# A change to a kernel

A Trainium2 kernel in raw Bass. Each change is traced through the code before it is run; then its result is given, and at the end why.

## The inputs

From the reference program:

~~~python
kernel_name = 'mk_metaformer_d1_conv_nhwc128_6bc11f'
~~~

The reference program's inputs, by name, type and shape:

~~~text
x: float32 [16, 128, 128, 128]
L0_conv_Wf: float32 [128, 128]
L0_conv_bf: float32 [128]
L0_conv_Wi: float32 [128, 128]
L0_conv_bi: float32 [128]
L0_conv_Wd: float32 [128, 128]
L0_conv_bd: float32 [128]
L0_conv_A_real: float32 [64, 7, 7]
L0_conv_A_imag: float32 [64, 7, 7]
L0_conv_B_real: float32 [64, 7, 7]
L0_conv_B_imag: float32 [64, 7, 7]
L0_ffn_W: float32 [128, 128]
L0_ffn_V: float32 [128, 128]
L0_ffn_gamma: float32 [128]
L0_ffn_beta: float32 [128]
~~~

## The kernel

This version passes the check below. Parts that the changes do not touch are left out, as marked.

~~~python
from contextlib import ExitStack
import concourse.bass as bass
from concourse import mybir
F32 = mybir.dt.float32
BF16 = mybir.dt.bfloat16
I32 = mybir.dt.int32
ALU = mybir.AluOpType
ACT = mybir.ActivationFunctionType
AX = mybir.AxisListType
LN1_EPS = 1e-6
LN2_EPS = 1e-5
BN_EPS = 1e-5
# ... lines 13 to 15 left out
WARM_BLOCKS = 2
STEP_BLOCK = 8
START_TOL = 2.0 ** -19
CHAIN = [(name, part) for names, parts in (
    (["b_straight", "b_cross"], [0]), (["b_straight", "b_cross"], [1]),
    (["softplus"], [0, 1]), (["gain"], [0, 1]), (["trace1"], [0, 1]), (["det1"], [0, 1]),
    (["inp"], [0, 1]), (["a_straight", "a_cross"], [0]), (["inp"], [2, 3]), (["a_straight", "a_cross"], [1]),
# ... lines 23 to 28 left out
def metaformer(nc, x, gate_w, gate_b, taps, dft, row_pick, ident_in, ffn_w, ffn_v, gamma, beta, out):
    NB, ROWS, P, C = x.shape
    H = C // 2
    T = ROWS * P
    HB = NB // 2
    NGRP = NB // 4
    L = T // CHUNKS
    SB = STEP_BLOCK
    BLOCKS = L // SB
    COLS = CHUNKS * NB
    HALF = COLS // 2
    NTOK = NB * T
    TILES = CHUNKS
    assert NB * SB == P and C == P and ROWS % 2 == 0 and BLOCKS % 4 == 0 and BLOCKS >= 8 and TILES % 8 == 0
    def chain_at(r, name, part):
        return r * len(CHAIN) + (CHAIN.index((name, part)) + 1)
    def square_at(r, name, half):
        return r * (2 * len(SQUARES)) + (2 * SQUARES.index(name) + half + 1)
    x1_dram = nc.dram_tensor("x1_dram", [T, NB, C], F32, kind="Internal").ap()
    with ExitStack() as whole:
        def sem(name):
            return whole.enter_context(nc.semaphore(name))
# ... lines 51 to 57 left out
        with ExitStack() as ctx:
            def sb(name, shape, dt=F32):
                return ctx.enter_context(nc.sbuf_tensor(name, shape, dt))
            def pb(name, shape):
                return ctx.enter_context(nc.psum_tensor(name, shape, F32))
            X = [sb(f"x_row{i}", [P, NB, C]) for i in range(3)]
            XN = sb("xn", [P, NB, C])
            XNT = sb("xn_t", [P, NB, P])
            FGS = [sb(f"forget{i}", [P, NB, C]) for i in range(2)]
            IGS = [sb(f"in_gate{i}", [P, NB, C]) for i in range(2)]
            SP = sb("soft", [P, NB, C])
            RL = sb("soft_relu", [P, NB, C])
            PAS = [sb(f"prod_a{i}", [P, NB, C]) for i in range(2)]
            PBuf = sb("prod_b", [P, NB, C])
            VV = sb("inp_vec", [P, NB, C])
            LNX = sb("ln_x1", [P, NB, C + 2])
            FSUM, FPROD, TR1, DT1, HS1, DT2, TR2, TR4, HS2, DT4, HS4, NN = [
                sb(n, [P, NB, H]) for n in ("forget_sum", "forget_prod", "trace1", "det1", "half1", "det2", "trace2",
                                            "trace4", "half2", "det4", "half4", "n_coef")]
# ... lines 77 to 91 stand in the diff
            bias_rest = sb("bias_rest", [P, 3 * C])
            bias_part = sb("bias_part", [P, 3 * C], BF16)
            bias_rows = sb("bias_rows", [P, 3 * C], BF16)
            pick = sb("row_pick", [P, 3])
            ones_bf = sb("ones_bf", [P, P], BF16)
            psT = pb("ps_turn", [P, 4, P])
            psG = pb("ps_gate", [P, 4, 512])
            psA = [pb(f"ps_add{i}", [P, 4, P]) for i in range(2)]
            psM = pb("ps_gram", [P, 512])
            setup = sem("setup")
            x_loaded = sem("x_loaded")
            dft_loaded = sem("dft_loaded")
            x1_stored = sem("x1_stored")
            stats1_ready = sem("stats1_ready")
# ... lines 106 to 111 stand in the diff
            coef_step = sem("coef_step")
            xn_ready = sem("xn_ready")
            xn_turned = sem("xn_turned")
            xnt_ready = sem("xnt_ready")
            gate_sums = sem("gate_sums")
            gate_read = sem("gate_read")
            soft_exp = sem("soft_exp")
            soft_ready = sem("soft_ready")
            chain = sem("chain")
            squares = sem("squares")
            bx_sums = sem("bx_sums")
            ah_sums = sem("ah_sums")
            x1_sums = sem("x1_sums")
            x1_copied = sem("x1_copied")
            lnx_ready = sem("lnx_ready")
# ... lines 127 to 132 stand in the diff
            SETUP_STEPS = 9
            block = ctx.enter_context(nc.Block())
            def rows(eng, row):
                row(-1, 5)
                row(0, 0)
                row(1, 1)
                turns = (ROWS - 5) // 6
                with eng.Fori(0, turns) as i:
                    for m in range(2, 8):
                        row(6 * i + m, m % 6)
                for r in range(6 * turns + 2, ROWS + 1):
                    row(r, r % 6)
            def fixed(r):
                return isinstance(r, int)
            def from_row(r, first):
                return not fixed(r) or r >= first
            def has_next(r):
                return not fixed(r) or r + 1 < ROWS
            def has_chain(r):
                return not fixed(r) or 0 <= r < ROWS
            def has_last(r):
                return from_row(r, 1)
# ... lines 155 to 159 left out
            def _(sp):
                for dst, src in ((ident[:, :], ident_in), (wg[:, :], gate_w), (taps_sb[:, :], taps),
                                 (pick[:, :], row_pick), (bias_all[:, :], gate_b.partition_broadcast(P))):
                    sp.dma_start(dst, src).then_inc(setup_loaded, 16)
                x_rows = x.rearrange("b r w c -> r w b c")
                x1_rows = x1_dram.rearrange("(r w) b c -> r w b c", w=P)
                def load(r, buf):
# ... lines 167 to 169 left out
                    sp.dma_start(E[:, :], dft[bass.ds(r, 1)].rearrange("o k w -> k (o w)")).then_inc(dft_loaded, 16)
                def row(r, m):
                    if fixed(r) and r < 0:
                        load(0, X[0])
                        sp.wait_ge(x_loaded, 32)
                        sp.wait_ge(coef_sums, 1)
                        load(1, X[1])
                        return
                    if has_last(r):
                        sp.wait_ge(x1_copied, NGRP * r)
# ... lines 180 to 182 left out
                    if not fixed(r) or r + 2 < ROWS:
                        sp.wait_ge(coef_sums, r + 2)
                        sp.sem_inc(sync_step, 1)
                        if has_last(r):
# ... lines 187 to 190 left out
                        load(r + 2, x_of(m, 2))
                rows(sp, row)
                sp.wait_ge(x1_stored, 16 * ROWS)
            @block.tensor
            def _(pe):
                pe.wait_ge(setup, SETUP_STEPS)
                pe.wait_ge(setup_loaded, 16 * 5)
                nc.tensor.matmul(psM[:, 0:C + 1], LNX[:, 0, 0:C], LNX[:, 0, 0:C + 1], start=True, stop=False)
                def add_up(bank, g, *terms):
                    for t in terms:
                        last = nc.tensor.matmul(psA[bank][:, :, :], ident[:, :], four(t, g), start=t is terms[0], stop=t is terms[-1])
                    return last
                def row(r, m):
                    PA = PAS[m % 2]
                    if has_next(r):
# ... lines 206 to 212 stand in the diff
                                pe.wait_ge(chain, chain_at(r - 1, "fah", g + 2))
                            else:
                                pe.wait_ge(x1_copied, NGRP * (r - 1) + g - 1)
                            pe.wait_ge(chain, chain_at(r - 1, "scalar_part", g // 2))
                            add_up(g % 2, g, x_of(m, -1), PAS[(m + 1) % 2], VV).then_inc(x1_sums, 1)
                    def bx(g):
                        if g >= 2:
                            pe.wait_ge(chain, chain_at(r, "inp", g - 2))
                        elif has_last(r):
                            pe.wait_ge(x1_copied, NGRP * (r - 1) + g + 3)
                        pe.wait_ge(chain, chain_at(r, "b_cross", g // 2))
                        add_up(g % 2, g, PA, PBuf).then_inc(bx_sums, 1)
                    def ah(g):
                        pe.wait_ge(chain, chain_at(r, "inp", g + 2) if g < 2 else chain_at(r, "fah", g - 2))
                        pe.wait_ge(chain, chain_at(r, "a_cross", g // 2))
                        add_up(g % 2, g, PA, PBuf).then_inc(ah_sums, 1)
                    def add_gram(half):
                        pe.wait_ge(lnx_ready, 2 * (r - 1) + half + 1)
                        for b in range(half * HB, (half + 1) * HB):
                            last = nc.tensor.matmul(psM[:, 0:C + 1], LNX[:, b, 0:C], LNX[:, b, 0:C + 1], start=False,
                                                    stop=fixed(r) and r == ROWS and b == NB - 1)
                        last.then_inc(gram_added, 1)
                    def gates(g):
                        if not has_next(r):
                            return
                        pe.wait_ge(xnt_ready, NGRP * (r + 1) + g + 1)
                        if from_row(r, 0) or g >= 1:
                            pe.wait_ge(gate_read, NGRP * (r + 1) + g)
# ... lines 241 to 244 left out
                    if has_chain(r):
                        bx(0)
                        bx(1)
                    if has_next(r):
                        for g in range(NGRP):
                            pe.wait_ge(xn_ready, NGRP * (r + 1) + g + 1)
                            if g == 0:
                                pe.wait_ge(coef_raw, r + 2)
                            else:
                                pe.wait_ge(xnt_ready, NGRP * (r + 1) + g)
                            for b in range(4):
                                last = nc.tensor.transpose(psT[:, b, :], XN[:, 4 * g + b, :], ident[:, :])
                            last.then_inc(xn_turned, 1)
                            if g < 2 and has_chain(r):
# ... lines 259 to 261 left out
                    elif has_chain(r):
                        bx(2)
                        bx(3)
                    if has_chain(r):
                        ah(0)
                        ah(1)
                        ah(2)
                        ah(3)
                    gates(1)
                    if has_last(r):
                        add_gram(0)
                    gates(2)
                    if has_last(r):
                        add_gram(1)
                    gates(3)
# ... lines 277 to 285 stand in the diff
                        n[0] += 1
# ... lines 287 to 357 stand in the diff
                act.wait_ge(setup, SETUP_STEPS)
                def halves(buf, h):
                    return buf[:, h * HB:(h + 1) * HB, :]
                def row(r, m):
                    def square(name, dst, src, after, bias=0.0):
                        for h in range(2):
                            act.wait_ge(chain, chain_at(r, after, h))
                            nc.scalar.activation(halves(dst, h), halves(src, h), ACT.Square, bias=bias).then_inc(squares, 1)
                    def gates(g):
                        if not has_next(r):
                            return
                        act.wait_ge(gate_sums, NGRP * (r + 1) + g + 1)
                        if g == 0 and has_last(r):
                            act.wait_ge(forget_pairs, r)
                        nc.scalar.activation(four(FGS[(m + 1) % 2], g), psG[:, :, 0:C], ACT.Sigmoid)
# ... lines 373 to 378 stand in the diff
                                                        bias=nmr1[:, b:b + 1], scale=rstd1[:, b:b + 1])
                        last.then_inc(xn_ready, 1)
                    def lnx(first):
                        for b in range(first, first + HB):
                            last = nc.scalar.activation(LNX[:, b, 0:C], x_of(m, -1)[:, b, :], ACT.Identity,
                                                        bias=nmr2[:, b:b + 1], scale=rstd2[:, b:b + 1])
                        last.then_inc(lnx_ready, 1)
                    def xnt(g):
                        act.wait_ge(xn_turned, NGRP * (r + 1) + g + 1)
                        nc.scalar.activation(four(XNT, g), psT[:, :, :], ACT.Identity).then_inc(xnt_ready, 1)
                    if has_next(r):
# ... lines 390 to 401 stand in the diff
                        xn(0)
                        xn(1)
                        xnt(0)
                        xn(2)
                        xnt(1)
                    if has_chain(r):
                        square("trace1_sq", TR2, TR1, "trace1")
                        square("det2", DT2, DT1, "det1")
                    if has_next(r):
                        xn(3)
                        xnt(2)
# ... lines 413 to 418 stand in the diff
                    if has_chain(r):
                        square("trace2_half_sq", HS2, TR2, "trace2", 0.5)
                        square("trace4_half_sq", HS4, TR4, "trace4", 0.5)
                    if has_next(r):
                        act.wait_ge(mag_ready, r + 2)
                        nc.scalar.activation(sig[:, :], mag[:, :], ACT.Sigmoid).then_inc(mag_sig, 1)
                    if has_last(r):
                        act.wait_ge(norm2_ready, r)
                        if from_row(r, 2):
                            act.wait_ge(gram_added, 2 * (r - 1))
                        lnx(0)
                    gates(1)
                    if has_last(r):
                        lnx(HB)
                    gates(2)
                    if has_chain(r):
                        for h in range(2):
                            act.wait_ge(chain, chain_at(r, "n1", h))
                            nc.scalar.activation(halves(AC, h), halves(NN, h), ACT.Identity, scale=-1.0, bias=1.0).then_inc(squares, 1)
                    gates(3)
                    if has_next(r):
                        act.wait_ge(gate_read, NGRP * (r + 2))
                        for h in range(2):
                            nc.scalar.activation(halves(SP, h), halves(SP, h), ACT.Exp, scale=-1.0).then_inc(soft_exp, 1)
                        for h in range(2):
                            act.wait_ge(soft_exp, 2 * (r + 1) + h + 1)
                            nc.scalar.activation(halves(SP, h), halves(SP, h), ACT.Ln, bias=1.0).then_inc(soft_ready, 1)
                rows(act, row)
            @block.vector
            def _(v):
                done = [0]
                def step(ins):
                    done[0] += 1
                    ins.then_inc(setup, 1)
                    v.wait_ge(setup, done[0])
                V = nc.vector
# ... lines 455 to 461 stand in the diff
                V.memset(minus_one[:, :], -1.0)
                V.memset(ones_bf[:, :], 1.0)
# ... lines 464 to 470 stand in the diff
                V.tensor_tensor(bias_rest[:, :], bias_all[:, :], bias_part[:, :], ALU.subtract)
                step(V.tensor_scalar(bias_rows[:, :], bias_part[:, :], pick[:, 0:1], None, ALU.mult))
                step(V.tensor_copy(bias_part[:, :], bias_rest[:, :]))
                step(V.tensor_tensor(bias_rest[:, :], bias_rest[:, :], bias_part[:, :], ALU.subtract))
                step(V.scalar_tensor_tensor(bias_rows[:, :], bias_part[:, :], pick[:, 1:2], bias_rows[:, :], ALU.mult, ALU.add))
                step(V.tensor_copy(bias_part[:, :], bias_rest[:, :]))
                step(V.scalar_tensor_tensor(bias_rows[:, :], bias_part[:, :], pick[:, 2:3], bias_rows[:, :], ALU.mult, ALU.add))
                def full(buf, h):
                    return buf[:, h * HB:(h + 1) * HB, :].rearrange("p b (k c) -> p b k c", k=2)
                def crossed(buf, h):
                    return full(buf, h)[:, :, ::-1, :]
                def pair(buf, h):
                    return buf[:, h * HB:(h + 1) * HB, :]
                def both(buf, h):
                    return pair(buf, h).unsqueeze(2).broadcast_to([P, HB, 2, H])
                STT, TT = V.scalar_tensor_tensor, V.tensor_tensor
                M, A, S = ALU.mult, ALU.add, ALU.subtract
                def row(r, m):
                    q, FG, IG, PA = coef[m % 2], FGS[m % 2], IGS[m % 2], PAS[m % 2]
                    order = iter(CHAIN)
                    def cf(k):
                        return q[:, k, :].unsqueeze(1).broadcast_to([P, HB, H])
                    def cf2(k, same):
                        a = q[:, k:k + 1, :].broadcast_to([P, 2, H]) if same else q[:, k:k + 2, :]
                        return a.unsqueeze(1).broadcast_to([P, HB, 2, H])
                    def at(name, make, parts=(0, 1), needs=None, square=None, sums=None):
                        for p in parts:
                            assert next(order) == (name, p)
                            if needs:
                                v.wait_ge(chain, chain_at(r, needs, p // 2 if sums else p))
                            if square:
                                v.wait_ge(squares, square_at(r, square, p))
                            if sums:
                                v.wait_ge(sums, NGRP * r + p + 1)
                            make(p).then_inc(chain, 1)
                    if has_chain(r):
                        v.wait_ge(coef_ready, r + 1)
                        v.wait_ge(xn_ready, NGRP * (r + 1))
                        for h in range(2):
                            at("b_straight", lambda h: TT(full(PA, h), full(XN, h), cf2(4, True), M), [h])
                            at("b_cross", lambda h: TT(full(PBuf, h), crossed(XN, h), cf2(5, False), M), [h])
                    if has_next(r):
                        v.wait_ge(x_loaded, 32 * (r + 2))
                        if from_row(r, 0):
                            v.wait_ge(norm1_ready, r + 1)
                        for b in range(NB):
                            last = V.bn_stats(stats1[:, b, :], x_of(m, 1)[:, b, :])
                        last.then_inc(stats1_ready, 1)
                    if has_chain(r):
# ... lines 520 to 522 left out
                        v.wait_ge(forget_pairs, r + 1)
                        at("trace1", lambda h: TT(pair(TR1, h), pair(FSUM, h), cf(0), M))
                        at("det1", lambda h: TT(pair(DT1, h), pair(FPROD, h), cf(3), M))
                    inp = lambda g: TT(four(VV, g), psA[g % 2][:, :, :], four(IG, g), M)
                    fah = lambda g: TT(four(PA, g), psA[g % 2][:, :, :], four(FG, g), M)
                    a_straight = lambda h: TT(full(PA, h), full(VV, h), cf2(0, True), M)
                    a_cross = lambda h: TT(full(PBuf, h), crossed(VV, h), cf2(1, False), M)
                    if has_chain(r):
                        at("inp", inp, [0, 1], needs="gain", sums=bx_sums)
                        v.wait_ge(chain, chain_at(r, "inp", 1))
                        at("a_straight", a_straight, [0])
                        at("a_cross", a_cross, [0])
                    if has_last(r):
                        v.wait_ge(x1_copied, NGRP * r)
                        if from_row(r, 2):
                            v.wait_ge(norm2_ready, r - 1)
                        for b in range(NB):
                            last = V.bn_stats(stats2[:, b, :], x_of(m, -1)[:, b, :])
                        last.then_inc(stats2_ready, 1)
                    if not has_chain(r):
                        return
                    at("inp", inp, [2, 3], needs="gain", sums=bx_sums)
                    v.wait_ge(chain, chain_at(r, "inp", 3))
                    at("a_straight", a_straight, [1])
                    at("a_cross", a_cross, [1])
                    at("trace2", lambda h: STT(pair(TR2, h), pair(DT1, h), -2.0, pair(TR2, h), M, A), square="det2")
                    at("e1", lambda h: STT(pair(HS1, h), pair(HS1, h), -0.25, pair(DT1, h), A, S), square="trace1_half_sq")
                    at("fah", fah, [0, 1], sums=ah_sums)
# ... lines 551 to 556 left out
                    at("fah", fah, [2, 3], sums=ah_sums)
# ... lines 558 to 571 left out
        with ExitStack() as ctx:
            def sb(name, shape, dt=F32):
                return ctx.enter_context(nc.sbuf_tensor(name, shape, dt))
# ... lines 575 to 579 left out
            LNT = [sb(f"ln_t{i}", [P, CHUNKS, SB, NB]) for i in range(2)]
            Y = [sb(f"y_t{i}", [P, CHUNKS, SB, NB]) for i in range(2)]
            START = sb("start", [P, CHUNKS, NB])
            NEXT = sb("next_start", [P, CHUNKS, NB])
            stats = sb("stats_block", [P, TILES, 6])
            eps = sb("eps_wide", [P, TILES])
            inv_c = sb("inv_c2", [P, TILES])
            minus_half = sb("minus_half2", [P, TILES])
            msum, mdif, vsum, rstd, nmr = [sb(n + "2", [P, TILES]) for n in ("msum", "mdif", "vsum", "rstd", "nmr")]
# ... lines 589 to 597 left out
            GROUPS = TILES // 4
# ... lines 599 to 603 left out
            stats2 = sem("stats2")
            norm2_step = sem("norm2_step")
# ... lines 606 to 656 left out
            def _(sp):
# ... lines 658 to 661 left out
                def sweep(k):
                    def load(n, slot):
                        src = n + (BLOCKS - WARM_BLOCKS) if k is None else n
# ... lines 665 to 667 left out
                        for j in range(0, CHUNKS, 8):
                            sp.dma_start(XT[slot % 4][:, j:j + 8, :],
                                         blocks_v[bass.ds(src, 1), :, j:j + 8].rearrange("o p j c -> p (o j) c")).then_inc(x_block, 16)
# ... lines 671 to 679 left out
                    def store(n, slot):
                        for h in range(2):
# ... lines 682 to 684 left out
                            for t in range(SB):
                                sp.dma_start(out_v[bass.ds(n, 1), t, :, js, :].rearrange("o b j c -> (o b) j c"),
                                             OUT[h][t * NB:(t + 1) * NB, :, :]).then_inc(out_stored[h], 16)
# ... lines 688 to 696 left out
            def _(pool):
                TT, TS = nc.gpsimd.tensor_tensor, nc.gpsimd.tensor_scalar
                pool.wait_ge(fold, FOLD_VAR)
                TT(vec[:, 6:7], vec[:, 5:6], minus_half[:, 0:1], ALU.pow).then_inc(fold_pool, 1)
                def sweep(k):
                    def norm(n, slot):
                        q = q_of(k, n)
                        m = [0]
                        def then(ins):
                            m[0] += 1
                            ins.then_inc(norm2_step, 1)
                            pool.wait_ge(norm2_step, 7 * q + m[0])
                        pool.wait_ge(stats2, q + 1)
                        TT(msum[:, :], stats[:, :, 1], stats[:, :, 4], ALU.add)
                        TT(mdif[:, :], stats[:, :, 1], stats[:, :, 4], ALU.subtract)
                        then(TT(vsum[:, :], stats[:, :, 2], stats[:, :, 5], ALU.add))
                        then(TT(mdif[:, :], mdif[:, :], minus_half[:, :], ALU.mult))
                        TT(vsum[:, :], vsum[:, :], inv_c[:, :], ALU.mult)
                        then(TT(mdif[:, :], mdif[:, :], mdif[:, :], ALU.mult))
                        then(TT(vsum[:, :], vsum[:, :], mdif[:, :], ALU.add))
                        then(TT(vsum[:, :], vsum[:, :], eps[:, :], ALU.add))
                        if not (k is None and n == 0):
                            pool.wait_ge(ln_block, q)
                        then(TT(rstd[:, :], vsum[:, :], minus_half[:, :], ALU.pow))
                        then(TT(msum[:, :], msum[:, :], minus_half[:, :], ALU.mult))
                        TT(nmr[:, :], msum[:, :], rstd[:, :], ALU.mult).then_inc(norm2, 1)
# ... lines 723 to 733 left out
            def _(pe):
# ... lines 735 to 764 left out
                def sweep(k):
# ... lines 766 to 773 left out
                    def steps(n, slot):
# ... lines 775 to 777 left out
                        for t in range(SB):
                            for g in range(2):
# ... lines 780 to 783 left out
                                else:
                                    pe.wait_ge(y_ready[g], zcount(k, n, t))
                                    src = Y[slot % 2] if t else Y[(slot + 1) % 2]
                                    rhs = src[:, chunks(g), (t - 1) % SB, :]
# ... lines 788 to 813 left out
            def _(act):
                act.wait_ge(fold, FOLD_STEPS)
                def copy_in(k, n, slot, g):
                    at = GROUPS * q_of(k, n) + g
                    act.wait_ge(ln_turned, at + 1)
                    nc.scalar.activation(LNT[slot % 2][:, 4 * g:4 * g + 4].rearrange("p j t b -> p j (t b)"), psI[g % 2][:, :, :],
                                         ACT.Identity).then_inc(lnt_copied, 1)
                def sweep(k):
# ... lines 822 to 824 left out
                    def steps(n, slot):
# ... lines 826 to 832 left out
                        for t in range(SB):
                            for g in range(2):
                                act.wait_ge(z_ready[g], zcount(k, n, t) + 1)
                                nc.scalar.activation(Y[slot % 2][:, chunks(g), t, :], psZ[g][t % 2][:, 0:HALF].rearrange("p (j b) -> p j b", b=NB),
# ... lines 837 to 844 left out
            def _(v):
                V = nc.vector
                TT, STT = V.tensor_tensor, V.scalar_tensor_tensor
                done = [0]
                def step(ins):
                    done[0] += 1
                    ins.then_inc(fold, 1)
                    v.wait_ge(fold, done[0])
                    return done[0]
                V.memset(eps[:, :], LN2_EPS)
                V.memset(inv_c[:, :], 1.0 / C)
                V.memset(minus_half[:, :], -0.5)
# ... lines 857 to 865 left out
                assert step(TT(prod[:, :], psO[0][:, 0, 0:C], w_t[:, :], ALU.mult)) == FOLD_PROD
                v.wait_ge(fold_pe, 4)
                step(V.tensor_scalar(vec[:, 3:4], psO[1][:, 0, 0:1], 1.0 / NTOK, None, ALU.mult))
                step(TT(vec[:, 4:5], vec[:, 3:4], vec[:, 3:4], ALU.mult))
                v.wait_ge(fold_pe, 5)
                step(STT(vec[:, 5:6], psI[1][:, 0, 0:1], 1.0 / NTOK, vec[:, 4:5], ALU.mult, ALU.subtract))
                assert step(V.tensor_scalar(vec[:, 5:6], vec[:, 5:6], 0.0, BN_EPS, ALU.max, ALU.add)) == FOLD_VAR
                v.wait_ge(fold_pool, 1)
                step(TT(vec[:, 7:8], vec[:, 6:7], vec[:, 0:1], ALU.mult))
                step(TT(vec[:, 8:9], vec[:, 3:4], vec[:, 7:8], ALU.mult))
                step(TT(vec[:, 9:10], vec[:, 1:2], vec[:, 8:9], ALU.subtract))
                assert step(V.tensor_scalar(prod[:, :], w_sb[:, :], vec[:, 7:8], None, ALU.mult)) == FOLD_SCALED
                v.wait_ge(fold_pe, 6)
                assert step(V.tensor_copy(ws_t[:, :], psI[0][:, 0, :])) == FOLD_STEPS
                def sweep(k):
                    def statistics(n, slot):
# ... lines 882 to 885 left out
                        for j in range(TILES):
                            last = V.bn_stats(stats[:, j, :], XT[slot % 4][:, j, :])
                        last.then_inc(stats2, 1)
                    def normalise(n, slot):
# ... lines 890 to 893 left out
                        for j in range(TILES):
                            last = V.tensor_scalar(LN[:, j, :], XT[slot % 4][:, j, :], rstd[:, j:j + 1], nmr[:, j:j + 1], ALU.mult, ALU.add)
                        last.then_inc(ln_block, 1)
                    def add(n, slot, g):
                        at = GROUPS * (k * BLOCKS + n) + g
                        half = (2 * g) // GROUPS
                        v.wait_ge(y_turned, at + 1)
                        if g == half * (GROUPS // 2) and not (fixed(n) and n == 0):
                            v.wait_ge(out_stored[half], 16 * SB * (k * BLOCKS + n))
                        o = OUT[half][:, (4 * g) % (TILES // 2):(4 * g) % (TILES // 2) + 4, :]
                        TT(o, XT[slot % 4][:, 4 * g:4 * g + 4, :], psO[g % 2][:, :, :], ALU.add).then_inc(added, 1)
# ... lines 905 to 909 left out
                    def period(n, slot):
                        if not (fixed(n) and n + 2 >= n_blocks(k)):
                            statistics(n + 2, slot + 2)
                        if k is not None and not (fixed(n) and n == 0):
                            for g in range(GROUPS):
                                add(n - 1, slot + 3, g)
# ... lines 916 to 919 left out
                    if k is not None:
                        for g in range(GROUPS):
                            add(BLOCKS - 1, last_slot, g)
# ... lines 923 to 929 left out
                    TT(NEXT[:, 1:CHUNKS, :], end, START[:, 1:CHUNKS, :], ALU.subtract).then_inc(check_step, 1)
                    v.wait_ge(check_step, 2 * k + 1)
                    V.tensor_reduce(worst[:, 0:1], NEXT[:, 1:CHUNKS, :], AX.XY, ALU.max, apply_absolute_value=True).then_inc(check_step, 1)
                    V.tensor_copy(START[:, 1:CHUNKS, :], end).then_inc(start_set, 1)
                    v.wait_ge(worst_turned, k + 1)
                    V.tensor_reduce(worst[0:1, 1:2], psI[0][0:1, 0, :], AX.X, ALU.max).then_inc(worst_max, 1)
                    v.wait_ge(worst_max, k + 1)
                    V.tensor_scalar(flag[0:1, 0:1], worst[0:1, 1:2], START_TOL, None, ALU.is_gt).then_inc(flag_set, 1)
                sweeps(v, sweep)
_OUTS = [((16, 128, 128, 128), "float32")]
def _layouts(inputs):
    import numpy as np
    x = np.ascontiguousarray(inputs["x"])
    rows, width = x.shape[1], x.shape[2]
    a_re, a_im, b_re, b_im = [np.asarray(inputs[f"L0_conv_{n}"]) for n in ("A_real", "A_imag", "B_real", "B_imag")]
# ... lines 945 to 953 stand in the diff
    i, j = np.divmod(np.arange(n), k)
    v = np.arange(width)[None, None, :]
    turns = (u * (i[None, :, None] + pad) + v * (j[None, :, None] + pad)) % size
    dft = np.zeros((rows, 128, width), np.float32)
    dft[:, 0:n] = np.cos(2 * np.pi * turns / size)
    dft[:, 64:64 + n] = np.sin(2 * np.pi * turns / size)
    return {
        "x": x,
        "gate_w": np.concatenate([np.asarray(inputs[f"L0_conv_W{g}"]) for g in "fid"], 1),
        "gate_b": np.concatenate([np.asarray(inputs[f"L0_conv_b{g}"]) for g in "fid"]),
        "taps": taps,
        "dft": dft,
        "row_pick": np.eye(128, 3, dtype=np.float32),
        "ident": np.eye(128, dtype=np.float32),
        "ffn_w": np.ascontiguousarray(inputs["L0_ffn_W"]),
        "ffn_v": np.ascontiguousarray(inputs["L0_ffn_V"]),
        "gamma": np.asarray(inputs["L0_ffn_gamma"]).reshape(128, 1),
        "beta": np.asarray(inputs["L0_ffn_beta"]).reshape(128, 1),
# ... lines 972 to 990 left out
~~~

## The check

Each version is built for the chip and then run in the instruction-level simulator with its race detector on. The run must end, and the outputs must be finite and agree with the reference within bounds. A version can fail by a data race, a semaphore race, a deadlock, NaN or inf, wrong values, a read of memory that it has not written, or a refusal by the build. The simulator fills memory that was never written with NaN and refuses most reads of bytes that still belong to an earlier tile.

## Change 1, to the kernel above

~~~diff
--- before.py
+++ after.py
@@ -77,15 +77,18 @@
             KK, AC = DT4, TR4
             stats1 = sb("stats_x", [P, NB, 6])
             stats2 = sb("stats_x1", [P, NB, 6])
-            eps1, eps2, inv_c, minus_half = [sb(n, [P, NB]) for n in ("eps1", "eps2", "inv_c", "minus_half")]
-            msum, mdif, vsum, rstd1, nmr1, rstd2, nmr2 = [
-                sb(n, [P, NB]) for n in ("msum", "mdif", "vsum", "rstd_x", "nmr_x", "rstd_x1", "nmr_x1")]
+            eps1, eps2, inv_c = [sb(n, [P, NB]) for n in ("eps1", "eps2", "inv_c")]
+            msum, mdif, vsum, minus_half_var, log_var, guess, newton, rstd1, nmr1, rstd2, nmr2 = [
+                sb(n, [P, NB]) for n in ("msum", "mdif", "vsum", "minus_half_var", "log_var", "guess", "newton",
+                                         "rstd_x", "nmr_x", "rstd_x1", "nmr_x1")]
             E = sb("dft_row", [P, P])
-            taps_sb = sb("taps", [P, 4 * H])
-            raw = sb("coef_raw", [P, 4 * H])
+            taps_sb = sb("taps", [P, 5 * H])
+            raw = sb("coef_raw", [P, 2 * H])
             msq = sb("mag_sq", [P, 2 * H])
-            mag, mag2, sig, half_c, mag_eps, radius, minus_one = [
-                sb(n, [P, H]) for n in ("mag", "mag2", "mag_sig", "half_c", "mag_eps", "radius", "minus_one")]
+            mag, mag2, minus_half_mag2, log_mag2, mag_guess, mag_newton, inv_mag, scale, sig = [
+                sb(n, [P, H]) for n in ("mag", "mag2", "minus_half_mag2", "log_mag2", "mag_guess", "mag_newton", "inv_mag", "scale", "mag_sig")]
+            mag_eps, radius, minus_one, minus_half, three_half, two = [
+                sb(n, [P, H]) for n in ("mag_eps", "radius", "minus_one", "minus_half", "three_half", "two")]
             coef = [sb(f"coef{i}", [P, 7, H]) for i in range(2)]
             wg = sb("gate_w", [P, 3 * C])
             bias_all = sb("bias_all", [P, 3 * C])
@@ -106,6 +109,13 @@
             stats2_ready = sem("stats2_ready")
             norm1_step = sem("norm1_step")
             norm2_step = sem("norm2_step_x1")
+            var1_ready = sem("var1_ready")
+            var2_ready = sem("var2_ready")
+            log1_done = sem("log1_done")
+            log2_done = sem("log2_done")
+            log_mag_done = sem("log_mag_done")
+            guess1_ready = sem("guess1_ready")
+            guess2_ready = sem("guess2_ready")
             norm1_ready = sem("norm1_ready")
             norm2_ready = sem("norm2_ready")
             forget_pairs = sem("forget_pairs")
@@ -127,6 +137,8 @@
             gram_added = sem("gram_added")
             coef_sums = sem("coef_sums")
             coef_raw = sem("coef_raw")
+            mag2_ready = sem("mag2_ready")
+            mag_guess_ready = sem("mag_guess_ready")
             mag_ready = sem("mag_ready")
             mag_sig = sem("mag_sig")
             coef_ready = sem("coef_ready")
@@ -206,7 +218,7 @@
                         pe.wait_ge(dft_loaded, 16 * (r + 2))
                         if from_row(r, 0):
                             pe.wait_ge(xnt_ready, NGRP * (r + 1))
-                        nc.tensor.matmul(psT[:, 0:2, :], E[:, :], taps_sb[:, :], start=True, stop=True).then_inc(coef_sums, 1)
+                        nc.tensor.matmul(psT[:, :, :].rearrange("p a b -> p (a b)")[:, 0:5 * H], E[:, :], taps_sb[:, :], start=True, stop=True).then_inc(coef_sums, 1)
                     if has_last(r):
                         for g in range(4):
                             if g < 2:
@@ -277,9 +289,9 @@
                 rows(pe, row)
             @block.gpsimd
             def _(pool):
-                NORM_STEPS, COEF_STEPS = 7, 9
+                NORM_STEPS, COEF_STEPS = 8, 15
                 pool.wait_ge(setup, SETUP_STEPS)
-                TT, TS = nc.gpsimd.tensor_tensor, nc.gpsimd.tensor_scalar
+                TT = nc.gpsimd.tensor_tensor
                 def counted(count, base):
                     n = [0]
                     def then(ins):
@@ -287,71 +299,84 @@
                         ins.then_inc(count, 1)
                         pool.wait_ge(count, base + n[0])
                     return then
-                def moments(then, stats, eps, rstd, nmr, free):
+                def moments(then, stats, eps, var_ready, guess_ready, nth, rstd, nmr, free):
+                    half = minus_half[:, 0:NB]
                     TT(msum[:, :], stats[:, :, 1], stats[:, :, 4], ALU.add)
                     TT(mdif[:, :], stats[:, :, 1], stats[:, :, 4], ALU.subtract)
                     then(TT(vsum[:, :], stats[:, :, 2], stats[:, :, 5], ALU.add))
-                    then(TT(mdif[:, :], mdif[:, :], minus_half[:, :], ALU.mult))
+                    then(TT(mdif[:, :], mdif[:, :], half, ALU.mult))
                     TT(vsum[:, :], vsum[:, :], inv_c[:, :], ALU.mult)
                     then(TT(mdif[:, :], mdif[:, :], mdif[:, :], ALU.mult))
                     then(TT(vsum[:, :], vsum[:, :], mdif[:, :], ALU.add))
-                    then(TT(vsum[:, :], vsum[:, :], eps[:, :], ALU.add))
+                    TT(vsum[:, :], vsum[:, :], eps[:, :], ALU.add).then_inc(var_ready, 1)
+                    pool.wait_ge(var_ready, nth)
+                    TT(minus_half_var[:, :], vsum[:, :], half, ALU.mult)
+                    then(TT(msum[:, :], msum[:, :], half, ALU.mult))
+                    pool.wait_ge(guess_ready, nth)
+                    then(TT(newton[:, :], guess[:, :], guess[:, :], ALU.mult))
+                    then(TT(newton[:, :], newton[:, :], minus_half_var[:, :], ALU.mult))
+                    then(TT(newton[:, :], newton[:, :], three_half[:, 0:NB], ALU.add))
                     free()
-                    then(TT(rstd[:, :], vsum[:, :], minus_half[:, :], ALU.pow))
-                    then(TT(msum[:, :], msum[:, :], minus_half[:, :], ALU.mult))
+                    then(TT(rstd[:, :], newton[:, :], guess[:, :], ALU.mult))
                     return TT(nmr[:, :], msum[:, :], rstd[:, :], ALU.mult)
                 def row(r, m):
-                    def norm_x1():
-                        if not has_last(r):
-                            return
+                    q = coef[(m + 1) % 2]
+                    coef_then = counted(coef_step, COEF_STEPS * (r + 1))
+                    def pairs(dst, op):
+                        FG = FGS[m % 2]
+                        return TT(dst[:, :, :], FG[:, :, 0:H], FG[:, :, H:C], op)
+                    if has_chain(r):
+                        pool.wait_ge(gate_read, NGRP * (r + 1))
+                        if from_row(r, 1):
+                            pool.wait_ge(chain, chain_at(r - 1, "det1", 1))
+                        pairs(FPROD, ALU.mult)
+                    if has_next(r):
+                        pool.wait_ge(coef_raw, r + 2)
+                        coef_then(TT(msq[:, :], raw[:, :], raw[:, :], ALU.mult))
+                        coef_then(TT(mag2[:, :], msq[:, 0:H], msq[:, H:2 * H], ALU.add))
+                        TT(mag2[:, :], mag2[:, :], mag_eps[:, :], ALU.add).then_inc(mag2_ready, 1)
+                        pool.wait_ge(mag2_ready, r + 2)
+                        coef_then(TT(minus_half_mag2[:, :], mag2[:, :], minus_half[:, :], ALU.mult))
+                    if has_chain(r):
+                        pool.wait_ge(chain, chain_at(r, "b_cross", 1))
+                        pairs(FSUM, ALU.add).then_inc(forget_pairs, 1)
+                    if has_next(r):
+                        def free1():
+                            if from_row(r, 0):
+                                pool.wait_ge(xn_ready, NGRP * (r + 1))
+                        pool.wait_ge(stats1_ready, r + 2)
+                        moments(counted(norm1_step, NORM_STEPS * (r + 1)), stats1, eps1, var1_ready, guess1_ready, r + 2,
+                                rstd1, nmr1, free1).then_inc(norm1_ready, 1)
+                        pool.wait_ge(mag_guess_ready, r + 2)
+                        coef_then(TT(mag_newton[:, :], mag_guess[:, :], mag_guess[:, :], ALU.mult))
+                        coef_then(TT(mag_newton[:, :], mag_newton[:, :], minus_half_mag2[:, :], ALU.mult))
+                        coef_then(TT(mag_newton[:, :], mag_newton[:, :], three_half[:, :], ALU.add))
+                        coef_then(TT(inv_mag[:, :], mag_newton[:, :], mag_guess[:, :], ALU.mult))
+                        TT(mag[:, :], mag2[:, :], inv_mag[:, :], ALU.mult).then_inc(mag_ready, 1)
+                        pool.wait_ge(mag_ready, r + 2)
+                        coef_then(TT(mag2[:, :], mag[:, :], mag_eps[:, :], ALU.add))
+                        coef_then(TT(mag2[:, :], mag2[:, :], inv_mag[:, :], ALU.mult))
+                        coef_then(TT(mag2[:, :], two[:, :], mag2[:, :], ALU.subtract))
+                        coef_then(TT(mag2[:, :], mag2[:, :], inv_mag[:, :], ALU.mult))
+                        coef_then(TT(scale[:, :], mag2[:, :], radius[:, :], ALU.mult))
+                    if has_last(r):
                         def free2():
                             if from_row(r, 2):
                                 pool.wait_ge(lnx_ready, 2 * (r - 1))
                         if has_next(r):
                             pool.wait_ge(norm1_ready, r + 2)
                         pool.wait_ge(stats2_ready, r)
-                        moments(counted(norm2_step, NORM_STEPS * (r - 1)), stats2, eps2, rstd2, nmr2, free2).then_inc(norm2_ready, 1)
-                    if has_chain(r):
-                        FG = FGS[m % 2]
-                        pool.wait_ge(gate_read, NGRP * (r + 1))
-                        if from_row(r, 1):
-                            pool.wait_ge(chain, chain_at(r - 1, "det1", 1))
-                        TT(FSUM[:, :, :], FG[:, :, 0:H], FG[:, :, H:C], ALU.add)
-                        TT(FPROD[:, :, :], FG[:, :, 0:H], FG[:, :, H:C], ALU.mult).then_inc(forget_pairs, 1)
+                        moments(counted(norm2_step, NORM_STEPS * (r - 1)), stats2, eps2, var2_ready, guess2_ready, r,
+                                rstd2, nmr2, free2).then_inc(norm2_ready, 1)
                     if has_next(r):
-                        def free1():
-                            if from_row(r, 0):
-                                pool.wait_ge(xn_ready, NGRP * (r + 1))
-                        pool.wait_ge(stats1_ready, r + 2)
-                        moments(counted(norm1_step, NORM_STEPS * (r + 1)), stats1, eps1, rstd1, nmr1, free1).then_inc(norm1_ready, 1)
-                    if not has_next(r):
-                        norm_x1()
-                        return
-                    q = coef[(m + 1) % 2]
-                    then = counted(coef_step, COEF_STEPS * (r + 1))
-                    pool.wait_ge(coef_raw, r + 2)
-                    then(TT(msq[:, :], raw[:, 0:2 * H], raw[:, 0:2 * H], ALU.mult))
-                    then(TT(mag2[:, :], msq[:, 0:H], msq[:, H:2 * H], ALU.add))
-                    then(TT(mag2[:, :], mag2[:, :], mag_eps[:, :], ALU.add))
-                    TT(mag[:, :], mag2[:, :], half_c[:, :], ALU.pow).then_inc(mag_ready, 1)
-                    norm_x1()
-                    pool.wait_ge(mag_ready, r + 2)
-                    then(TT(mag2[:, :], mag[:, :], mag_eps[:, :], ALU.add))
-                    then(TT(mag2[:, :], mag2[:, :], minus_one[:, :], ALU.pow))
-                    pool.wait_ge(mag_sig, r + 2)
-                    then(TT(mag2[:, :], mag2[:, :], sig[:, :], ALU.mult))
-                    then(TT(mag2[:, :], mag2[:, :], radius[:, :], ALU.mult))
-                    if from_row(r, 1):
-                        pool.wait_ge(chain, chain_at(r - 1, "a_cross", 1))
-                    TT(q[:, 0, :], raw[:, 0:H], mag2[:, :], ALU.mult)
-                    TS(q[:, 5, :], raw[:, 3 * H:4 * H], -1.0, 0.0, ALU.mult, ALU.add)
-                    TS(q[:, 4, :], raw[:, 2 * H:3 * H], 1.0, 0.0, ALU.mult, ALU.add)
-                    TS(q[:, 6, :], raw[:, 3 * H:4 * H], 1.0, 0.0, ALU.mult, ALU.add)
-                    then(TT(q[:, 2, :], raw[:, H:2 * H], mag2[:, :], ALU.mult))
-                    TT(q[:, 1, :], q[:, 2, :], minus_one[:, :], ALU.mult)
-                    TT(msq[:, 0:H], q[:, 0, :], q[:, 0, :], ALU.mult)
-                    then(TT(msq[:, H:2 * H], q[:, 2, :], q[:, 2, :], ALU.mult))
-                    TT(q[:, 3, :], msq[:, 0:H], msq[:, H:2 * H], ALU.add).then_inc(coef_ready, 1)
+                        pool.wait_ge(mag_sig, r + 2)
+                        coef_then(TT(scale[:, :], scale[:, :], sig[:, :], ALU.mult))
+                        TT(q[:, 0, :], raw[:, 0:H], scale[:, :], ALU.mult)
+                        coef_then(TT(q[:, 2, :], raw[:, H:2 * H], scale[:, :], ALU.mult))
+                        TT(q[:, 1, :], q[:, 2, :], minus_one[:, :], ALU.mult)
+                        TT(msq[:, 0:H], q[:, 0, :], q[:, 0, :], ALU.mult)
+                        coef_then(TT(msq[:, H:2 * H], q[:, 2, :], q[:, 2, :], ALU.mult))
+                        TT(q[:, 3, :], msq[:, 0:H], msq[:, H:2 * H], ALU.add).then_inc(coef_ready, 1)
                 rows(pool, row)
             @block.scalar
             def _(act):
@@ -373,6 +398,14 @@
                         nc.scalar.activation(four(IGS[(m + 1) % 2], g), psG[:, :, C:2 * C], ACT.Sigmoid)
                         nc.scalar.activation(four(RL, g), psG[:, :, 2 * C:3 * C], ACT.Relu)
                         nc.scalar.activation(four(SP, g), psG[:, :, 2 * C:3 * C], ACT.Abs).then_inc(gate_read, 1)
+                    def inverse_root(src, log, dst, ready, nth, log_done, done):
+                        act.wait_ge(ready, nth)
+                        nc.scalar.activation(log[:, :], src[:, :], ACT.Ln).then_inc(log_done, 1)
+                        act.wait_ge(log_done, nth)
+                        nc.scalar.activation(dst[:, :], log[:, :], ACT.Exp, scale=-0.5).then_inc(done, 1)
+                    def mag_root():
+                        if has_next(r):
+                            inverse_root(mag2, log_mag2, mag_guess, mag2_ready, r + 2, log_mag_done, mag_guess_ready)
                     def xn(g):
                         for b in range(4 * g, 4 * g + 4):
                             last = nc.scalar.activation(XN[:, b, :], x_of(m, 1)[:, b, :], ACT.Identity,
@@ -390,12 +423,21 @@
                         act.wait_ge(coef_sums, r + 2)
                         if from_row(r, 0):
                             act.wait_ge(coef_ready, r + 1)
-                        nc.scalar.activation(raw[:, :], psT[:, 0:2, :].rearrange("p a b -> p (a b)"), ACT.Identity).then_inc(coef_raw, 1)
+                        if from_row(r, 1):
+                            act.wait_ge(chain, chain_at(r - 1, "a_cross", 1))
+                        sums = psT[:, :, :].rearrange("p a b -> p (a b)")
+                        nc.scalar.activation(coef[(m + 1) % 2][:, 4:7, :].rearrange("p k c -> p (k c)"), sums[:, 2 * H:5 * H], ACT.Identity)
+                        nc.scalar.activation(raw[:, :], sums[:, 0:2 * H], ACT.Identity).then_inc(coef_raw, 1)
                     if has_last(r):
                         for g in range(NGRP):
+                            if g == 2:
+                                mag_root()
                             act.wait_ge(x1_sums, NGRP * (r - 1) + g + 1)
                             nc.scalar.activation(four(x_of(m, -1), g), psA[g % 2][:, :, :], ACT.Identity).then_inc(x1_copied, 1)
+                    else:
+                        mag_root()
                     if has_next(r):
+                        inverse_root(vsum, log_var, guess, var1_ready, r + 2, log1_done, guess1_ready)
                         act.wait_ge(norm1_ready, r + 2)
                         if from_row(r, 0):
                             act.wait_ge(chain, chain_at(r, "b_cross", 1))
@@ -413,6 +455,9 @@
                         xnt(3)
                     if has_chain(r):
                         square("trace1_half_sq", HS1, TR1, "trace1", 0.5)
+                    if has_last(r):
+                        inverse_root(vsum, log_var, guess, var2_ready, r, log2_done, guess2_ready)
+                    if has_chain(r):
                         square("trace2_sq", TR4, TR2, "trace2")
                         square("det4", DT4, DT2, "trace2")
                     gates(0)
@@ -455,7 +500,8 @@
                 V.memset(eps1[:, :], LN1_EPS)
                 V.memset(eps2[:, :], LN2_EPS)
                 V.memset(minus_half[:, :], -0.5)
-                V.memset(half_c[:, :], 0.5)
+                V.memset(three_half[:, :], 1.5)
+                V.memset(two[:, :], 2.0)
                 V.memset(inv_c[:, :], 1.0 / C)
                 V.memset(mag_eps[:, :], SPECTRAL_EPS)
                 V.memset(radius[:, :], SPECTRAL_RADIUS)
@@ -464,7 +510,8 @@
                 step(V.memset(LNX[:, :, :], 0.0))
                 v.wait_ge(setup_loaded, 16 * 5)
                 V.tensor_scalar(taps_sb[64:P, H:2 * H], taps_sb[64:P, H:2 * H], -1.0, None, ALU.mult)
-                V.tensor_scalar(taps_sb[64:P, 3 * H:4 * H], taps_sb[64:P, 3 * H:4 * H], -1.0, None, ALU.mult)
+                V.tensor_scalar(taps_sb[0:64, 3 * H:4 * H], taps_sb[0:64, 3 * H:4 * H], -1.0, None, ALU.mult)
+                V.tensor_scalar(taps_sb[64:P, 4 * H:5 * H], taps_sb[64:P, 4 * H:5 * H], -1.0, None, ALU.mult)
                 V.memset(LNX[:, :, C:C + 1], 1.0)
                 step(V.tensor_scalar(bias_all[:, 0:C], bias_all[:, 0:C], 2.0, None, ALU.add))
                 step(V.tensor_copy(bias_part[:, :], bias_all[:, :]))
@@ -945,9 +992,9 @@
     c, k, _ = a_re.shape
     n = k * k
     t = [a.reshape(c, n).T for a in (a_re, a_im, b_re, b_im)]
-    taps = np.zeros((128, 4 * c), np.float32)
-    taps[0:n] = np.concatenate([t[0], t[1], t[2], t[3]], 1)
-    taps[64:64 + n] = np.concatenate([t[1], t[0], t[3], t[2]], 1)
+    taps = np.zeros((128, 5 * c), np.float32)
+    taps[0:n] = np.concatenate([t[0], t[1], t[2], t[3], t[3]], 1)
+    taps[64:64 + n] = np.concatenate([t[1], t[0], t[3], t[2], t[2]], 1)
     size = width
     pad = (size - k) // 2
     u = np.arange(rows)[:, None, None]
~~~

### Trace

1. Diff in order.
   - SBUF tiles: `minus_half` becomes [P, H]. `minus_half_var`, `log_var`, `guess`, `newton` are new at [P, NB], and several [P, H] tiles are new. `taps_sb` is 5H wide, `raw` is 2H, and `half_c` is gone.
   - Semaphores: seven for the variance, log and guess handshakes, plus `mag2_ready` and `mag_guess_ready`.
   - PE: the coefficient matmul writes 5H = 320 columns of `psT`.
   - Pool: step constants become 8 and 15, `moments` uses a Newton step, and the row body is reordered.
   - ACT: `inverse_root` and `mag_root` are new; the coefficient copy is split between `coef[..][:, 4:7]` and `raw`.
   - Vector: constants and tap signs. Host: five tap blocks.

2. Shapes. With P = 128, NB·SB = 128 and SB = 8, NB is 16 and H is 64. `minus_half[:, 0:NB]` and `three_half[:, 0:NB]` are [128, 16] and match `mdif`. The matmul output is 320 fp32, or 1280 bytes, inside the one bank of `psT`. The ACT destination `[:, 4:7, :]` holds 192 elements, as does `sums[:, 2 * H:5 * H]`. Net SBUF growth is about 2 KB.

3. Tap signs. Block 3 should hold the negated imaginary part of B, and block 4 the positive one. Rows 0:64 carry t[3] and rows 64: carry t[2]. The old code negated the lower half of block 3 to form Im, then used its negative in q5. Now block 3 negates the upper-partition complement (rows 0:64), which is the negative of block 4 with rows 64: negated. So q5 = −Im and q6 = +Im, as before.

4. Does the ACT write of `coef[(m + 1) % 2]` overtake vector reads of row r−1? ACT waits for `chain_at(r - 1, "a_cross", 1)`, which is after that row's b, trace1, det1 and a products in the chain. Pool's own a_cross wait is gone, but its `coef_raw` wait at r+2 follows ACT's. That ordering carries over to q0 to q3.

5. Is `raw` overwritten while Pool reads it? ACT waits for `coef_ready` at r+1, which Pool raises after its products. `psT` transposes wait for `coef_raw`, carried by the second of the two in-order ACT reads. Closed.

6. FPROD and FSUM split. FPROD waits for `gate_read` and for det1 of row r−1; FSUM comes later and raises `forget_pairs`. Both writes precede the vector wait, on one FIFO engine.

7. Handshake at row −1: `mag2_ready` 1 → ACT Ln, Exp → `mag_guess_ready` 1; `var1_ready` 1 → `guess1_ready` 1. ACT does mag first and var second, and Pool produces mag2 before it waits on stats, so no cycle arises. At r = 1 ACT's mag_root stands between copies 1 and 2. Pool reaches `mag2_ready` with only `gate_read`, det1 of row 0 and `coef_raw` 3, all earlier work. var2 at r = 1 counts 1 in both engines. `guess` is rewritten only after the next variance, which Pool issues after the previous rstd wait in `moments`.

8. COEF_STEPS by count: msq 1, mag2 2, minus_half_mag2 3, three newton 6, inv_mag 7, four mag2 11, scale 12, scale·sig 13, q2 14, msq 15. The constant 15 agrees.

9. NORM_STEPS by count: vsum add 1, `mdif` times half 2, `mdif` squared 3, vsum plus mdif 4, msum 5, newton three times 6, 7, 8, and `then(TT(rstd[:, :], newton[:, :], guess[:, :], ALU.mult))` 9. The vsum-plus-eps and `minus_half_var` instructions do not use `then`. There are nine increments, yet `NORM_STEPS, COEF_STEPS = 8, 15`. The old body has vsum 1, mdif 2, 3, vsum 4, 5, rstd 6, msum 7, which matched its 7.

10. What does the mismatch do? The wait is `pool.wait_ge(count, base + n[0])` with base 8·(r+1).
    - Row −1: base 0, waits 1 to 9, values 1 to 9. Exact.
    - Row 0: base 8, while `norm1_step` already stands at 9. The first `then` raises it to 10 but waits for 9, already met. The second raises it to 11 and waits for 10. Every wait is one increment behind.
    - Row 1: base 16 against 18, two behind. A middle row r is r+1 behind, so after about eight rows all nine waits are already met on entry.
    - `norm2_step`, with base 8·(r−1), is exact at r = 1 and drifts from r = 2.
    Nothing deadlocks, because stale waits only pass too soon.

11. Which accesses lose their order at row 0? The second `then` reads `mdif`, which `TT(mdif[:, :], stats[:, :, 1], stats[:, :, 4], ALU.subtract)` wrote two instructions earlier. The only wait between is for 9, met by row −1. Then `TT(mdif, mdif, mdif)` reads the product of the second `then`, while the wait so far covers only 10, the vsum add. The three newton steps chain the same way: each reads the result that the preceding wait no longer covers. nmr reads rstd after a wait for 17, while rstd brings the count to 18.

12. Does anything else order them? The `var_ready` and `guess_ready` waits are exact, but they stand after the mdif and vsum chain and before the newton chain, so neither falls between these pairs. The Trainium skill's GPSIMD page says that consecutive Pool instructions are no barrier between cores, and that completion gates only what waits on the semaphore. It places the silicon hazard on partitions another core wrote, and these operands stay in their own partitions, so the real values may well come out right. A race detector judges by the semaphore, though, and no completion wait joins writer and reader here; the kernel puts such a wait before each dependent read elsewhere.

13. Weighing. The riskiest other changes, the coef write and the shared `guess`, are closed by the a_cross wait and by the variance handshakes. The fault is the stale `norm1_step` wait: certain from row 0 on every schedule, and first met on `mdif`. An older threshold is not itself ambiguous, since all increments come from Pool alone, so an unordered read-after-write is likelier than a semaphore race. Wrong values would come only behind it. The forecast is a data race, with some doubt whether the detector counts same-engine Pool pairs.

Verdict before the run: it fails with a data race (chance of passing: 12 in 100).

### Result

The version failed with a data race.

~~~text
RaceCondition: Single-core race (core 0)
READ(mdif) without proper synchronization with prior op WRITE(mdif) which is Pool instruction #49, but this READ is only synchronized with Pool instructions through #46.
Prior Instruction I-2689 :  PL TensorTensor out=[dt.float32@mdif_set:[[16, 128], [1, 16]]] in=[dt.float32@stats_x_set+1:[[96, 128], [6, 16]], dt.float32@stats_x_set+4:[[96, 128], [6, 16]]] op=AluOpType.subtract 
Current Instruction I-2692 :  PL TensorTensor wait:S[norm1_step]>=9 out=[dt.float32@mdif_set:[[16, 128], [1, 16]]] in=[dt.float32@mdif_set:[[16, 128], [1, 16]], dt.float32@minus_half_set:[[64, 128], [1, 16]]] op=AluOpType.mult  update:S[norm1_step]++1
~~~

## Trying a fix

Step 9 found it: nine `then` increments in `moments` against `NORM_STEPS` 8. The message's `norm1_step>=9` is step 10's stale row 0 wait, and the pair is step 11's: the `mdif` subtract is Pool #49, while synchronization reaches only #46. `norm2_step` shares the constant.

~~~diff
--- before.py
+++ after.py
@@ -290,5 +290,5 @@
             @block.gpsimd
             def _(pool):
-                NORM_STEPS, COEF_STEPS = 8, 15
+                NORM_STEPS, COEF_STEPS = 9, 15
                 pool.wait_ge(setup, SETUP_STEPS)
                 TT = nc.gpsimd.tensor_tensor
~~~

With 9, each call of `moments` starts at the count its semaphore already holds, for `norm1_step` and `norm2_step` alike, so every wait again covers the preceding steps. The last wait equals the nine increments, so no deadlock follows. `COEF_STEPS` recounts to 15. The remaining risk is a fault in the new log and guess handshakes that the early stop hid; their counts and orders appear closed. Chance of passing: 88 in 100.

The patched version passed the check.

The run confirms that with 9 the check finds no uncovered read, and that no fault in the new log and guess handshakes was hidden behind the first. The patched version was not run on a chip. The patch cures the fault: every wait in `moments` is again first met by its own row's increments. It gives up no part of the change and adds no instruction. One constant mends both `norm1_step` and `norm2_step`.

## Why change 1 failed

The deciding rule comes from the message and the code: the check accepts a Pool read of what an earlier Pool instruction wrote only behind an explicit Pool drain or a wait that is met only once the writer, or a later Pool compute instruction, has completed. In the kernel before the change, seven `then` calls matched the constant 7, so each wait was first met by its own row's increment.

Chip harm is unclear: both operands start at the same partition, and the Trainium skill's GPSIMD page describes stale reads where a different core wrote.

The trace in hindsight. Steps 9 to 11 decided it, and `mdif` was the first unprotected read, as forecast. Step 11 errs in one detail: the first newton step reads only `guess`, which the exact `guess_ready` wait covers, so the uncovered reads in that chain are those of the second and third newton steps and of rstd, followed by the read of rstd for nmr. Step 8's count of 15 coefficient steps holds, and the patched version passed with it unchanged. Step 13's doubt whether the detector counts Pool against Pool is settled: it does. Step 12's remark that real values may come out right stays open; the simulator runs do not settle it.

To carry over. When a change adds or removes counted instructions in a helper whose waits use a per-row base, recount the increments per call against the base constant, and follow the second trip. There a constant that is too small first lets a wait pass too early, and one that is too large first makes a wait that its own increments cannot meet.
